# A change to a kernel

A Trainium2 kernel in raw Bass. Each change is traced through the code before it is run; then its result is given, and at the end why.

## The inputs

The reference program's inputs, by name, type and shape:

~~~text
L0_attn_x: float32 [8, 256, 128]
L0_attn_Wq: float32 [128, 128]
L0_attn_Wk: float32 [128, 128]
L0_attn_Wv: float32 [128, 128]
L0_ffn_Wg: float32 [128, 8]
L0_ffn_W1: float32 [8, 128, 512]
L0_ffn_b1: float32 [8, 512]
L0_ffn_W2: float32 [8, 512, 128]
L0_ffn_b2: float32 [8, 128]
L0_c: float32 [8, 128]
L0_wmod: float32 [128, 768]
L1_attn_W_qkv: float32 [384, 128]
L1_attn_b_qkv: float32 [384]
L1_attn_W_out: float32 [128, 128]
L1_attn_b_out: float32 [128]
L1_ffn_Wr: float32 [128, 8]
L1_ffn_br: float32 [8]
L1_ffn_W1: float32 [8, 128, 512]
L1_ffn_b1: float32 [8, 512]
L1_ffn_W2: float32 [8, 512, 128]
L1_ffn_b2: float32 [8, 128]
L1_c: float32 [8, 128]
L1_wmod: float32 [128, 768]
~~~

## The kernel

This version passes the check below. Parts that the changes do not touch are left out, as marked.

~~~python
import math
from contextlib import ExitStack
import concourse.bass as bass
from concourse import mybir
ALU = mybir.AluOpType
ACT = mybir.ActivationFunctionType
AX_X = mybir.AxisListType.X
F32 = mybir.dt.float32
BF16 = mybir.dt.bfloat16
I32 = mybir.dt.int32
P = 128
B = 8
T = 256
D = 128
N = B * T
NT = N // P
TB = T // P
E = 8
FF = 512
FC = FF // P
HEADS = 16
HD = D // HEADS
HP = HEADS // 2
BL = 64
NB = T // BL
VW = 2 * HD + 1
TOPK = 2
CAP = (N * 2 // E, math.ceil(1.2 * N / E))
NJ = [-(-c // P) for c in CAP]
ROWS = N + 4 * P
BITS = 30
ATT_SCALE = float(D) ** -0.5
LOC_SCALE = float(HD) ** -0.5
EPS = 1e-5
NEG = -1e30
LOOK = 3
def adaln_moe_kernel(nc, a, out):
    with ExitStack() as ctx:
        def sb(name, shape, dt=F32):
            return ctx.enter_context(nc.sbuf_tensor(name, shape, dt))
        def sem(name):
            return ctx.enter_context(nc.semaphore(name))
        bank = [ctx.enter_context(nc.psum_tensor(f"bank{i}", [P, 512], F32)) for i in range(8)]
        h_dram = [nc.dram_tensor(f"h_rows{l}", [ROWS, D], F32).ap() for l in range(2)]
        y_dram = [nc.dram_tensor(f"y_rows{l}", [ROWS, D], F32).ap() for l in range(2)]
        mod_dram = [nc.dram_tensor(f"mod_rows{l}", [B, 4 * D], F32).ap() for l in range(2)]
        ident = sb("ident", [P, P])
# ... lines 48 to 50 left out
        same = sb("same", [P, P], BF16)
        before = sb("before", [P, P], BF16)
        causal = sb("causal", [P, 3 * P])
        iota_row = sb("iota_row", [P, P], BF16)
        tile_no = sb("tile_no", [P, E, NT], BF16)
        part_no = sb("part_no", [P, 1])
        spare = sb("spare", [P, 4])
        nspare = sb("nspare", [P, 4])
        minus_half = sb("minus_half", [P, TB])
        head_mask = sb("head_mask", [P, HEADS])
        zeros = sb("zeros", [P, 4, D])
        vec_rows = sb("vec_rows", [P, P])
        vec_cols = sb("vec_cols", [P, P])
        B1C, BQC, CC = (0, E * FC), 2 * E * FC, (2 * E * FC + 3, 2 * E * FC + 3 + B)
        wmod = [sb(f"wmod{l}", [D, 6 * D]) for l in range(2)]
        w_att = sb("w_att", [D, 3, D])
        w_qkv = sb("w_qkv", [P, 3, D])
        w_qkvT = sb("w_qkvT", [D, 3, D])
        w_out = sb("w_out", [P, D])
        w_outT = sb("w_outT", [D, D])
        w_outT2 = sb("w_outT2", [D // 2, 2, D])
        b_out = sb("b_out", [P, D])
        bo_row = sb("bo_row", [P, D])
# ... lines 74 to 84 left out
        GA, SB_, CB, GB = range(4)
# ... lines 86 to 104 left out
        arena = sb("arena", [P, 2 * NB * HP * 2 * BL])
        q_mask = arena[:, :].rearrange("p (a n h k q) -> p a n h k q", a=2, n=NB, h=HP, k=2)
        hid = arena[:, 0:4096].rearrange("p (a c t) -> p a c t", a=2, c=FC)
        onehot = arena[:, 4096:6144].bitcast(BF16).rearrange("p (a i t) -> p a i t", a=2, i=NT)
        xg = arena[:, 6144:6144 + LOOK * 512].rearrange("p (a j d) -> p a j d", a=LOOK, j=4)
        v_grp = sb("v_grp", [P, 2, NB, 2, HP // 2, VW])
        o_blk = sb("o_blk", [P, 2, D // 2])
# ... lines 112 to 117 left out
        top8 = sb("top8", [P, NT, E])
        val = sb("val", [P, E, NT])
        valT = sb("valT", [P, P])
        junk = sb("junk", [P, P])
        cand = sb("cand", [P, 1], I32)
        cand_x = sb("cand_x", [P, 1], I32)
        step_i = sb("step_i", [P, BITS + 1], I32)
        step_f = sb("step_f", [P, BITS + 1])
        clear = sb("clear", [P, 1], I32)
        count = sb("count", [P, 1], BF16)
        cnt2 = sb("cnt2", [P, 2])
        cnt_b = sb("cnt_b", [P, 2, P], BF16)
        thr_b = sb("thr_b", [P, P])
        above = sb("above", [P, P], BF16)
        equal = sb("equal", [P, P], BF16)
        room = sb("room", [P, P])
        pos = sb("pos", [P, P])
        fits = sb("fits", [P, P])
        chosen = sb("chosen", [P, P])
        hi = sb("hi", [P, P])
        lo = sb("lo", [P, E, NT])
        gate_p = sb("gate_p", [P, 3, P], BF16)
        gate_r = sb("gate_r", [P, 2, P])
        slot_rhs = sb("slot_rhs", [P, P, 6, 4], BF16)
        slot = sb("slot", [P, 2, 6, 4])
        row_f = sb("row_f", [P, 2, 4])
        row_g = sb("row_g", [P, 2, 4])
# ... lines 145 to 151 left out
        s_wmod_in = sem("s_wmod_in")
        s_watt_in = sem("s_watt_in")
        s_wqkv_in = sem("s_wqkv_in")
        s_vec_in = sem("s_vec_in")
        s_bout_in = sem("s_bout_in")
# ... lines 157 to 166 left out
        s_scat = sem("s_scat")
        s_x_out = sem("s_x_out")
        s_zero_set = sem("s_zero_set")
        s_const_set = sem("s_const_set")
        s_vecT_done = sem("s_vecT_done")
        s_vecT_ready = sem("s_vecT_ready")
        s_ec_ready = sem("s_ec_ready")
# ... lines 174 to 178 left out
        s_wT_done = sem("s_wT_done")
        s_wT_ready = sem("s_wT_ready")
        s_bo_done = sem("s_bo_done")
        s_mv_ready = [sem(f"s_mv_ready{i}") for i in range(4)]
        s_rstd_ready = [sem(f"s_rstd_ready{i}") for i in range(4)]
        s_z_ready = sem("s_z_ready")
        s_tz_done = sem("s_tz_done")
# ... lines 186 to 193 left out
        s_qk_ready = sem("s_qk_ready")
        s_v_ready = sem("s_v_ready")
# ... lines 196 to 218 left out
        s_ex_in = sem("s_ex_in")
        s_ex_ready = sem("s_ex_ready")
        s_val_ready = sem("s_val_ready")
        s_valT_done = sem("s_valT_done")
        s_count_ready = sem("s_count_ready")
        s_total_done = sem("s_total_done")
        s_thr_ready = sem("s_thr_ready")
        s_thrT_done = sem("s_thrT_done")
        s_mask_ready = sem("s_mask_ready")
        s_prefix_done = sem("s_prefix_done")
        s_hot_ready = sem("s_hot_ready")
        s_slot_done = sem("s_slot_done")
# ... lines 231 to 238 left out
        s_dve_c = sem("s_dve_c")
# ... lines 240 to 243 left out
            def link(ins):
                n[0] += 1
                ins.then_inc(done, 1)
                eng.wait_ge(done, n[0])
# ... lines 248 to 256 left out
        def _(sp):
# ... lines 258 to 263 left out
                         a["L1_attn_b_qkv"].rearrange("(c p) -> c p", p=P)).then_inc(s_vec_in, 16)
            xs = a["L0_attn_x"].rearrange("b (t p) d -> p (b t) d", p=P)
            sp.dma_start(x[:, 0:4, :], xs[:, 0:4, :]).then_inc(s_x_in[0], 16)
            sp.dma_start(wmod[0][:], a["L0_wmod"]).then_inc(s_wmod_in, 16)
            for i, n in enumerate(("Wq", "Wk", "Wv")):
                sp.dma_start(w_att[:, i, :], a[f"L0_attn_{n}"]).then_inc(s_watt_in, 16)
            for q in range(1, 4):
                sp.dma_start(x[:, 4 * q:4 * q + 4, :], xs[:, 4 * q:4 * q + 4, :]).then_inc(s_x_in[q], 16)
            sp.dma_start(wmod[1][:], a["L1_wmod"]).then_inc(s_wmod_in, 16)
            sp.dma_start(w_gate[0][:], a["L0_ffn_Wg"]).then_inc(s_gate_in, 16)
            sp.dma_start(w_gate[1][:], a["L1_ffn_Wr"]).then_inc(s_gate_in, 16)
            sp.dma_start(b_gate[:], a["L1_ffn_br"].rearrange("(o e) -> o e", o=1).partition_broadcast(P)
# ... lines 276 to 318 left out
        def _(pool):
            link = chain(pool, s_pool_c)
            g = nc.gpsimd
            g.memset(zeros[:].rearrange("p a d -> p (a d)"), 0.0).then_inc(s_zero_set, 1)
            link(g.memset(ident[:], 0.0))
            link(g.affine_select(out=ident[:], in_=ident[:], compare_op=ALU.not_equal, fill=1.0, base=0,
                                 pattern=[[-1, P]], channel_multiplier=1))
            g.memset(ones[:], 1.0)
            g.memset(minus_half[:], -0.5)
            link(g.memset(ones_b[:], 1.0))
            g.iota(iota_row[:], [[1, P]], base=0, channel_multiplier=0, allow_small_or_imprecise_dtypes=True)
            g.iota(tile_no[:], [[0, E], [1, NT]], base=0, channel_multiplier=0, allow_small_or_imprecise_dtypes=True)
            g.iota(part_no[:], [[0, 1]], base=0, channel_multiplier=1, allow_small_or_imprecise_dtypes=True)
            g.iota(spare[:], [[P, 4]], base=N, channel_multiplier=1, allow_small_or_imprecise_dtypes=True)
            g.iota(nspare[:], [[-P, 4]], base=-N, channel_multiplier=-1, allow_small_or_imprecise_dtypes=True)
            for k in range(BITS):
                g.memset(step_f[:, k:k + 1], float(2 ** (BITS - 1 - k)))
            g.memset(step_f[:, BITS:BITS + 1], 0.0)
            link(g.memset(v_grp[:].rearrange("p a n h j c -> p (a n h j c)"), 0.0))
            for k in range(2):
                link(g.memset(v_grp[BL * k:BL * k + BL, :, :, k, :, 2 * HD:VW].rearrange("p a n j c -> p (a n) (j c)"),
# ... lines 340 to 355 left out
            link(g.affine_select(out=head_mask[:], in_=head_mask[:], compare_op=ALU.is_ge, fill=0.0, base=HD - 1,
                                 pattern=[[HD, HEADS]], channel_multiplier=-1))
            g.memset(ones[:, 0:1], 1.0).then_inc(s_const_set, 1)
            def pow_(u):
                n, b = u // B, u % B
                pool.wait_ge(s_mv_ready[n], b + 1)
                g.tensor_tensor(rstd[:, n, TB * b:TB * b + TB], var_eps[:, n, TB * b:TB * b + TB],
                                minus_half[:], ALU.pow).then_inc(s_rstd_ready[n], 1)
            def h2_(l, b):
                u = B * l + b
                pool.wait_ge(s_z2_ready, u + 1)
                if u >= 2:
                    pool.wait_ge(s_h2_out[b % 2], 16 * (u // 2))
                if u >= 2:
                    pool.wait_ge(s_t2_done, u - 1)
                pool.wait_ge(s_mod_in[l], 16)
                hb = h2[:, b % 2]
                cb = mod_b[l][:, b:b + 1, CB, :].to_broadcast([P, TB, D])
                sh = mod_b[l][:, b:b + 1, SB_, :].to_broadcast([P, TB, D])
                link(g.tensor_tensor(z2[:, b % 2], z2[:, b % 2], cb, ALU.mult))
                g.tensor_tensor(hb, z2[:, b % 2], sh, ALU.add).then_inc(s_h2_ready, 1)
# ... lines 377 to 386 left out
            def gather(l, e):
                if e == 0:
                    pool.wait_ge(s_h2_out[0], 16 * B // 2 * (l + 1))
                    pool.wait_ge(s_h2_out[1], 16 * B // 2 * (l + 1))
                    pool.wait_ge(s_zero_y, 16 * 2 * (1 + ROWS // (4 * P)))
                pool.wait_ge(s_idx_ready, E * l + e + 1)
                if E * l + e >= LOOK:
                    pool.wait_ge(s_tg_done, E * l + e + 1 - LOOK)
                for j in range(NJ[l]):
                    m = slot_rows(l, j)
                    g.indirect_dma_start(out=xg[0:m, e % LOOK, j, :], out_offset=None, in_=h_dram[l],
                                         in_offset=bass.IndirectOffsetOnAxis(ap=row_idx[0:m, e, j:j + 1], axis=0)
                                         ).then_inc(s_gath[e % LOOK], 16)
            def scatter(l, e):
                pool.wait_ge(s_o_ready, E * l + e + 1)
                if E * l + e >= 1:
                    pool.wait_ge(s_scat, 16 * scat_count(l, e))
                for j in range(NJ[l]):
                    m = slot_rows(l, j)
                    g.indirect_dma_start(out=y_dram[l],
                                         out_offset=bass.IndirectOffsetOnAxis(ap=row_idx[0:m, e, j:j + 1], axis=0),
                                         in_=o_e[0:m, e % 2, j, :], in_offset=None, compute_op=ALU.add
                                         ).then_inc(s_scat, 16)
            for st in range(B + 6):
                if 0 <= st - 5 < B:
                    h2_(0, st - 5)
                if 0 <= st - 4 < B:
                    pow_(B + st - 4)
                if 0 <= st < B:
                    pow_(st)
            for e in range(-LOOK, E):
                if e + LOOK < E:
                    gather(0, e + LOOK)
                if e >= 0:
                    scatter(0, e)
            for st in range(B + 6):
                if 0 <= st - 5 < B:
                    h2_(1, st - 5)
# ... lines 425 to 427 left out
                    qm_(st - 1)
                if 0 <= st - 4 < B:
                    pow_(3 * B + st - 4)
            for e in range(-LOOK, E):
                if e + LOOK < E:
                    gather(1, e + LOOK)
                if e >= 0:
                    scatter(1, e)
        @block.scalar
        def _(act):
            g = nc.scalar
            link = chain(act, s_act_c)
            act.wait_ge(s_vecT_ready, 1)
            g.activation(silu_t[:], vec_cols[:, CC[0]:CC[0] + 2 * B].rearrange("p (l b) -> p l b", l=2),
                         ACT.Exp, scale=-1.0).then_inc(s_ec_ready, 1)
# ... lines 443 to 478 left out
            def h2T_(u):
                act.wait_ge(s_t2_done, u + 1)
                if u >= 2:
                    act.wait_ge(s_lg_done, u - 1)
                g.copy(h2T[:, u % 2, :], bank[7][:, 0:T]).then_inc(s_h2T_ready, 1)
            def experts(l, fn):
                for e in range(-1, E):
                    u = E * l + e + 1
                    if e + 1 < E:
                        w = CAP[l]
                        act.wait_ge(s_tg_done, u + 1)
                        if u >= 2:
                            act.wait_ge(s_f1_done, FC * (u - 1))
                        g.copy(xgT[:, (e + 1) % 2, 0:w], bank[6][:, 0:w]).then_inc(s_xgT_ready, 1)
                        if u >= 2:
                            act.wait_ge(s_f2_done, u - 1)
                        for c in range(FC):
                            act.wait_ge(s_f1_done, FC * u + c + 1)
                            k = B1C[l] + FC * (e + 1) + c
                            g.activation(hid[:, (e + 1) % 2, c, 0:w], bank[c % 2][:, 0:w], fn,
                                         bias=vec_cols[:, k:k + 1]).then_inc(s_hid_ready, 1)
            for st in range(B + 6):
# ... lines 501 to 510 left out
                if 0 <= st - 5 < B:
                    h2T_(st - 5)
            act.wait_ge(s_lg_ready, B)
            g.activation(ex[:], lg[:], ACT.Exp, scale=-1.0).then_inc(s_ex_ready, 1)
            experts(0, ACT.Gelu)
            def vg_(b):
                act.wait_ge(s_lv_done, b + 1)
                if b >= 2:
                    act.wait_ge(s_lpv_done, NB * (b - 1))
                for k in range(2):
                    r = slice(BL * k, BL * k + BL)
# ... lines 522 to 559 left out
        def _(pe):
            g = nc.tensor
            def transposes(dst, srcs):
                c = 0
                for src in srcs:
                    m, k = src.shape[1], src.shape[0]
                    ins = g.transpose(dst[0:m, c:c + k], src, ident[0:k, 0:k])
                    c += k
                return ins
            pe.wait_ge(s_const_set, 1)
            pe.wait_ge(s_vec_in, 16 * 5)
            rows = CC[1] + B
            transposes(bank[0], [vec_rows[0:rows, :]]).then_inc(s_vecT_done, 1)
# ... lines 573 to 646 left out
            def search(l):
                pe.wait_ge(s_val_ready, l + 1)
                transposes(bank[0], [val[:].rearrange("p e i -> p (e i)")]).then_inc(s_valT_done, 1)
                for k in range(BITS):
                    pe.wait_ge(s_count_ready, BITS * l + k + 1)
                    g.matmul(bank[2][:, 0:1], same[:], count[:], start=True, stop=True).then_inc(s_total_done, 1)
                pe.wait_ge(s_thr_ready, l + 1)
                transposes(bank[3], [thr_b[:]]).then_inc(s_thrT_done, 1)
                pe.wait_ge(s_mask_ready, l + 1)
                pb = bank[0]
                for k, m in enumerate((above, equal)):
                    c = pb[:, k * P:(k + 1) * P]
                    g.matmul(c, upper[:], m[:], start=True, stop=False)
                    g.matmul(c, cnt_b[:, k, :], before[:], start=False, stop=True)
                g.matmul(pb[:, 2 * P:3 * P], cnt_b[:, 0, :], same[:], start=True, stop=True
                         ).then_inc(s_prefix_done, 1)
            def slots(l, e):
                u = E * l + e
                pe.wait_ge(s_hot_ready, u + 1)
                if u >= 2:
                    pe.wait_ge(s_slot_free, u - 1)
                for i in range(NT):
                    ins = g.matmul(bank[4 + e % 2][:, 0:24], onehot[:, e % 2, i, :],
                                   slot_rhs[:, e * NT + i].rearrange("p q j -> p (q j)"),
                                   start=(i == 0), stop=(i == NT - 1))
                ins.then_inc(s_slot_done, 1)
            def tg(l, e):
                u = E * l + e
                r = e % LOOK
                before_ = sum(NJ[ll] for ll in range(l + 1) for ee in range(E)
                              if ee % LOOK == r and (ll < l or ee <= e))
                pe.wait_ge(s_gath[r], 16 * before_)
                if u >= 1:
                    pe.wait_ge(s_xgT_ready, u)
                transposes(bank[6], [xg[0:slot_rows(l, j), r, j, :] for j in range(NJ[l])]).then_inc(s_tg_done, 1)
            def f1(l, e):
                u = E * l + e
                pe.wait_ge(s_w1_in[l], 16)
                pe.wait_ge(s_xgT_ready, u + 1)
                for c in range(FC):
                    if FC * u + c >= 2:
                        pe.wait_ge(s_hid_ready, FC * u + c - 1)
                    g.matmul(bank[c % 2][:, 0:CAP[l]], w1[l][:, e, c * P:(c + 1) * P], xgT[:, e % 2, 0:CAP[l]],
                             start=True, stop=True).then_inc(s_f1_done, 1)
            def f2(l, e):
                u = E * l + e
                pe.wait_ge(s_w2_in[l], 16)
                if u >= 2:
                    pe.wait_ge(s_o_ready, u - 1)
                pe.wait_ge(s_hid_ready, FC * (u + 1))
                for j in range(NJ[l]):
                    m = slot_rows(l, j)
                    for c in range(FC):
                        ins = g.matmul(bank[2 + e % 2][0:m, j * D:(j + 1) * D], hid[:, e % 2, c, j * P:j * P + m],
                                       w2[l][:, e, c, :], start=(c == 0), stop=(c == FC - 1))
                ins.then_inc(s_f2_done, 1)
            def experts(l):
                for e in range(-LOOK, E):
                    if 0 <= e + 1 < E:
                        tg(l, e + 1)
                        f1(l, e + 1)
                    if e + LOOK < E:
                        slots(l, e + LOOK)
                    if e >= 0:
                        f2(l, e)
            for st in range(B + 5):
                if 0 <= st - 5 < B:
                    t2(0, st - 5)
# ... lines 715 to 723 left out
                    tz(st)
                if 0 <= st - 2 < B:
                    tp(st - 2)
            pe.wait_ge(s_wqkv_in, 32)
            pe.wait_ge(s_qk_ready, B)
            pe.wait_ge(s_v_ready, B)
            transposes(bank[2], [w_qkv[:, i, :] for i in range(3)] + [w_out[:]]).then_inc(s_wT_done, 1)
            transposes(bank[3], [w_out[:, 0:D // 2], w_out[:, D // 2:D]]).then_inc(s_wT_done, 1)
            pe.wait_ge(s_wT_ready, 1)
            g.matmul(bank[1][:, 0:D], vec_cols[:, BQC + 2:BQC + 3].to_broadcast([P, P]), w_outT[:],
                     start=True, stop=True).then_inc(s_bo_done, 1)
            search(0)
            experts(0)
            def k_(b):
# ... lines 738 to 819 left out
        def _(dve):
# ... lines 821 to 913 left out
            def values_sigmoid():
                dve.wait_ge(s_ex_ready, 1)
                link(g.tensor_scalar(ex[:], ex[:], 1.0, None, ALU.add))
                link(g.reciprocal(val[:].rearrange("p e i -> p i e"), ex[:]))
# ... lines 918 to 943 left out
                link(g.scalar_tensor_tensor(out=val[:].rearrange("p e i -> p i e"), in0=tmp_a[:], scalar=-1.0,
                                            in1=ex[:], op0=ALU.add, op1=ALU.add))
            def search(l):
                g.memset(junk[:, 0:1], 0.0).then_inc(s_val_ready, 1)
                if l == 0:
                    link(g.tensor_copy(step_i[:], step_f[:]))
                link(g.tensor_copy(cand[:], step_i[:, 0:1]))
                dve.wait_ge(s_valT_done, l + 1)
                link(g.tensor_copy(valT[:], bank[0][:, 0:P]))
                thr = cand[:].bitcast(F32)
                for k in range(BITS):
                    g.tensor_scalar(junk[:], valT[:], thr, None, ALU.is_ge, ALU.add, accum_out=count[:]
                                    ).then_inc(s_count_ready, 1)
                    link(g.tensor_tensor(cand_x[:], cand[:], step_i[:, k + 1:k + 2], ALU.bitwise_xor))
                    dve.wait_ge(s_total_done, BITS * l + k + 1)
                    link(g.tensor_scalar(clear[:], bank[2][:, 0:1], float(CAP[l]), step_f[:, k:k + 1],
                                         ALU.is_lt, ALU.mult))
                    link(g.tensor_tensor(cand[:], cand_x[:], clear[:], ALU.bitwise_xor))
                g.tensor_scalar(thr_b[:], ones[:], thr, None, ALU.mult).then_inc(s_thr_ready, 1)
                link(g.tensor_scalar(junk[:], valT[:], thr, None, ALU.is_gt, ALU.add, accum_out=cnt2[:, 0:1]))
                link(g.tensor_scalar(junk[:], valT[:], thr, None, ALU.is_equal, ALU.add, accum_out=cnt2[:, 1:2]))
                for k in range(2):
                    g.tensor_scalar(cnt_b[:, k, :], ones_b[:], cnt2[:, k:k + 1], None, ALU.mult)
                v2 = val[:].rearrange("p e i -> p (e i)")
                link(g.tensor_copy(gate_p[:, 0, :], v2))
                link(g.tensor_tensor(gate_r[:, 0, :], v2, gate_p[:, 0, :], ALU.subtract))
                link(g.tensor_copy(gate_p[:, 1, :], gate_r[:, 0, :]))
                link(g.tensor_tensor(gate_r[:, 1, :], gate_r[:, 0, :], gate_p[:, 1, :], ALU.subtract))
                link(g.tensor_copy(gate_p[:, 2, :], gate_r[:, 1, :]))
                dve.wait_ge(s_thrT_done, l + 1)
                g.tensor_tensor(above[:], v2, bank[3][:, 0:P], ALU.is_gt)
                g.tensor_tensor(equal[:], v2, bank[3][:, 0:P], ALU.is_equal).then_inc(s_mask_ready, 1)
                dve.wait_ge(s_prefix_done, l + 1)
                n_above, n_equal = bank[0][:, 0:P], bank[0][:, P:2 * P]
                link(g.tensor_scalar(room[:], bank[0][:, 2 * P:3 * P], -1.0, float(CAP[l]), ALU.mult, ALU.add))
                link(g.tensor_tensor(pos[:], n_equal, room[:], ALU.min))
                link(g.tensor_tensor(fits[:], n_equal, room[:], ALU.is_lt))
                link(g.tensor_tensor(pos[:], n_above, pos[:], ALU.add))
                link(g.tensor_tensor(chosen[:], equal[:], fits[:], ALU.mult))
                link(g.tensor_tensor(chosen[:], chosen[:], above[:], ALU.add))
                link(g.tensor_scalar(hi[:], pos[:], float(P), None, ALU.is_ge))
                for k in (2, 3):
                    link(g.scalar_tensor_tensor(out=hi[:], in0=pos[:], scalar=float(k * P), in1=hi[:],
                                                op0=ALU.is_ge, op1=ALU.add))
                link(g.scalar_tensor_tensor(out=lo[:].rearrange("p e i -> p (e i)"), in0=hi[:], scalar=-float(P),
                                            in1=pos[:], op0=ALU.mult, op1=ALU.add))
                for j in range(4):
                    ins = g.scalar_tensor_tensor(out=slot_rhs[:, :, 0, j], in0=hi[:], scalar=float(j), in1=chosen[:],
                                                 op0=ALU.is_equal, op1=ALU.mult)
                link(ins)
                g.tensor_scalar(slot_rhs[:, :, 1, :], slot_rhs[:, :, 0, :], part_no[:, 0:1], None, ALU.mult)
                cols = [tile_no[:].rearrange("p e i -> p (e i)")] + [gate_p[:, k, :] for k in range(3)]
                for k, c in enumerate(cols):
                    ins = g.tensor_tensor(slot_rhs[:, :, 2 + k, :], slot_rhs[:, :, 0, :],
                                          c.unsqueeze(2).to_broadcast([P, P, 4]), ALU.mult)
                link(ins)
            def onehots(l, e):
                u = E * l + e
                if u >= 2:
                    dve.wait_ge(s_slot_done, u - 1)
                for i in range(NT):
                    ins = g.tensor_scalar(onehot[:, e % 2, i, :], iota_row[:], lo[:, e, i:i + 1], None, ALU.is_equal)
                ins.then_inc(s_hot_ready, 1)
            def slot_info(l, e):
                u = E * l + e
                k = e % 2
                dve.wait_ge(s_slot_done, u + 1)
                if l == 1:
                    dve.wait_ge(s_scat, 16 * scat_count(l, 0))
# ... lines 1013 to 1040 left out
                                          ALU.mult)
                ins.then_inc(s_o_ready, 1)
            def experts(l):
                for e in range(-LOOK, E):
                    if e + LOOK < E:
                        onehots(l, e + LOOK)
                        slot_info(l, e + LOOK)
                    if e >= 0:
                        expert_out(l, e)
            for st in range(B + 6):
                if st == 1:
                    modulation()
# ... lines 1053 to 1063 left out
                    lg_(0, st - 5)
                if 0 <= st - 3 < B:
                    layer_stats(B + st - 3)
            dve.wait_ge(s_wT_done, 2)
            g.tensor_copy(w_qkvT[:].rearrange("p k d -> p (k d)"), bank[2][:, 0:3 * D])
            g.tensor_copy(w_outT2[:].rearrange("p k d -> p (k d)"), bank[3][0:D // 2, 0:2 * D])
            g.tensor_copy(w_outT[:], bank[2][:, 3 * D:4 * D]).then_inc(s_wT_ready, 1)
            dve.wait_ge(s_bo_done, 1)
            dve.wait_ge(s_bout_in, 16)
            g.tensor_tensor(bo_row[:], bank[1][:, 0:D], b_out[:], ALU.add)
            values_sigmoid()
            search(0)
            experts(0)
            def lqk_(b):
                dve.wait_ge(s_qkv_done, B + b + 1)
                if b >= 2:
                    dve.wait_ge(s_ls_done, NB * (b - 1))
# ... lines 1081 to 1143 left out
_OUT = ((B, T, D), "float32")
def kernel(**inputs):
# ... lines 1146 to 1151 left out
    for name, value in inputs.items():
        arr = _np.ascontiguousarray(value)
        arrays[f"in_{name}"] = arr
        aps[name] = nc.dram_tensor(f"in_{name}", arr.shape, _mybir.dt.from_np(arr.dtype), kind="ExternalInput").ap()
    out = nc.dram_tensor("out_x", _OUT[0], _mybir.dt.from_np(_np.dtype(_OUT[1])), kind="ExternalOutput").ap()
# ... lines 1157 to 1160 left out
~~~

## The check

Each version is built for the chip and then run in the instruction-level simulator with its race detector on. The run must end, and the outputs must be finite and agree with the reference within bounds. A version can fail by a data race, a semaphore race, a deadlock, NaN or inf, wrong values, a read of memory that it has not written, or a refusal by the build. The simulator fills memory that was never written with NaN and refuses most reads of bytes that still belong to an earlier tile.

## Change 1, to the kernel above

~~~diff
--- before.py
+++ after.py
@@ -28,7 +28,8 @@
 CAP = (N * 2 // E, math.ceil(1.2 * N / E))
 NJ = [-(-c // P) for c in CAP]
 ROWS = N + 4 * P
-BITS = 30
+ROUNDS = 15
+TRY = 3
 ATT_SCALE = float(D) ** -0.5
 LOC_SCALE = float(HD) ** -0.5
 EPS = 1e-5
@@ -51,9 +52,8 @@
         same = sb("same", [P, P], BF16)
         before = sb("before", [P, P], BF16)
         causal = sb("causal", [P, 3 * P])
-        iota_row = sb("iota_row", [P, P], BF16)
-        tile_no = sb("tile_no", [P, E, NT], BF16)
-        part_no = sb("part_no", [P, 1])
+        iota_t = sb("iota_t", [P, P, NT], BF16)
+        hi_no = sb("hi_no", [P, 4])
         spare = sb("spare", [P, 4])
         nspare = sb("nspare", [P, 4])
         minus_half = sb("minus_half", [P, TB])
@@ -62,7 +62,8 @@
         vec_rows = sb("vec_rows", [P, P])
         vec_cols = sb("vec_cols", [P, P])
         B1C, BQC, CC = (0, E * FC), 2 * E * FC, (2 * E * FC + 3, 2 * E * FC + 3 + B)
-        wmod = [sb(f"wmod{l}", [D, 6 * D]) for l in range(2)]
+        wmod_2 = sb("wmod_2", [D, 2, 6 * D])
+        wmod = [wmod_2[:, l, :] for l in range(2)]
         w_att = sb("w_att", [D, 3, D])
         w_qkv = sb("w_qkv", [P, 3, D])
         w_qkvT = sb("w_qkvT", [D, 3, D])
@@ -105,7 +106,7 @@
         arena = sb("arena", [P, 2 * NB * HP * 2 * BL])
         q_mask = arena[:, :].rearrange("p (a n h k q) -> p a n h k q", a=2, n=NB, h=HP, k=2)
         hid = arena[:, 0:4096].rearrange("p (a c t) -> p a c t", a=2, c=FC)
-        onehot = arena[:, 4096:6144].bitcast(BF16).rearrange("p (a i t) -> p a i t", a=2, i=NT)
+        onehot = arena[:, 4096:6144].bitcast(BF16).rearrange("p (a t i) -> p a t i", a=2, i=NT)
         xg = arena[:, 6144:6144 + LOOK * 512].rearrange("p (a j d) -> p a j d", a=LOOK, j=4)
         v_grp = sb("v_grp", [P, 2, NB, 2, HP // 2, VW])
         o_blk = sb("o_blk", [P, 2, D // 2])
@@ -119,12 +120,14 @@
         val = sb("val", [P, E, NT])
         valT = sb("valT", [P, P])
         junk = sb("junk", [P, P])
-        cand = sb("cand", [P, 1], I32)
-        cand_x = sb("cand_x", [P, 1], I32)
-        step_i = sb("step_i", [P, BITS + 1], I32)
-        step_f = sb("step_f", [P, BITS + 1])
+        cand = sb("cand", [P, TRY], I32)
+        cand_x = sb("cand_x", [P, TRY], I32)
+        step_i = sb("step_i", [P, ROUNDS + 1, TRY], I32)
+        step_f = sb("step_f", [P, ROUNDS + 1, TRY])
+        fails = sb("fails", [P, TRY])
+        clear_f = sb("clear_f", [P, 1])
         clear = sb("clear", [P, 1], I32)
-        count = sb("count", [P, 1], BF16)
+        count = sb("count", [P, TRY], BF16)
         cnt2 = sb("cnt2", [P, 2])
         cnt_b = sb("cnt_b", [P, 2, P], BF16)
         thr_b = sb("thr_b", [P, P])
@@ -134,11 +137,11 @@
         pos = sb("pos", [P, P])
         fits = sb("fits", [P, P])
         chosen = sb("chosen", [P, P])
-        hi = sb("hi", [P, P])
-        lo = sb("lo", [P, E, NT])
-        gate_p = sb("gate_p", [P, 3, P], BF16)
+        hi = sb("hi", [P, E, NT])
+        lo = sb("lo", [P, E, NT], BF16)
+        aux = sb("aux", [P, P, 5], BF16)
         gate_r = sb("gate_r", [P, 2, P])
-        slot_rhs = sb("slot_rhs", [P, P, 6, 4], BF16)
+        slot_rhs = wmod_2[:].rearrange("p l k -> p (l k)").bitcast(BF16).rearrange("p (t q j) -> p t q j", q=6, j=4)
         slot = sb("slot", [P, 2, 6, 4])
         row_f = sb("row_f", [P, 2, 4])
         row_g = sb("row_g", [P, 2, 4])
@@ -167,6 +170,7 @@
         s_scat = sem("s_scat")
         s_x_out = sem("s_x_out")
         s_zero_set = sem("s_zero_set")
+        s_ident_set = sem("s_ident_set")
         s_const_set = sem("s_const_set")
         s_vecT_done = sem("s_vecT_done")
         s_vecT_ready = sem("s_vecT_ready")
@@ -179,6 +183,7 @@
         s_wT_done = sem("s_wT_done")
         s_wT_ready = sem("s_wT_ready")
         s_bo_done = sem("s_bo_done")
+        s_bo_ready = sem("s_bo_ready")
         s_mv_ready = [sem(f"s_mv_ready{i}") for i in range(4)]
         s_rstd_ready = [sem(f"s_rstd_ready{i}") for i in range(4)]
         s_z_ready = sem("s_z_ready")
@@ -219,6 +224,8 @@
         s_ex_in = sem("s_ex_in")
         s_ex_ready = sem("s_ex_ready")
         s_val_ready = sem("s_val_ready")
+        s_step_set = sem("s_step_set")
+        s_gate_ready = sem("s_gate_ready")
         s_valT_done = sem("s_valT_done")
         s_count_ready = sem("s_count_ready")
         s_total_done = sem("s_total_done")
@@ -264,12 +271,12 @@
                          a["L1_attn_b_qkv"].rearrange("(c p) -> c p", p=P)).then_inc(s_vec_in, 16)
             xs = a["L0_attn_x"].rearrange("b (t p) d -> p (b t) d", p=P)
             sp.dma_start(x[:, 0:4, :], xs[:, 0:4, :]).then_inc(s_x_in[0], 16)
-            sp.dma_start(wmod[0][:], a["L0_wmod"]).then_inc(s_wmod_in, 16)
+            sp.dma_start(wmod[0], a["L0_wmod"]).then_inc(s_wmod_in, 16)
             for i, n in enumerate(("Wq", "Wk", "Wv")):
                 sp.dma_start(w_att[:, i, :], a[f"L0_attn_{n}"]).then_inc(s_watt_in, 16)
             for q in range(1, 4):
                 sp.dma_start(x[:, 4 * q:4 * q + 4, :], xs[:, 4 * q:4 * q + 4, :]).then_inc(s_x_in[q], 16)
-            sp.dma_start(wmod[1][:], a["L1_wmod"]).then_inc(s_wmod_in, 16)
+            sp.dma_start(wmod[1], a["L1_wmod"]).then_inc(s_wmod_in, 16)
             sp.dma_start(w_gate[0][:], a["L0_ffn_Wg"]).then_inc(s_gate_in, 16)
             sp.dma_start(w_gate[1][:], a["L1_ffn_Wr"]).then_inc(s_gate_in, 16)
             sp.dma_start(b_gate[:], a["L1_ffn_br"].rearrange("(o e) -> o e", o=1).partition_broadcast(P)
@@ -319,21 +326,20 @@
         def _(pool):
             link = chain(pool, s_pool_c)
             g = nc.gpsimd
+            link(g.memset(ident[:], 0.0))
+            g.affine_select(out=ident[:], in_=ident[:], compare_op=ALU.not_equal, fill=1.0, base=0,
+                            pattern=[[-1, P]], channel_multiplier=1).then_inc(s_ident_set, 1)
+            link(g.memset(minus_half[:], -0.5))
             g.memset(zeros[:].rearrange("p a d -> p (a d)"), 0.0).then_inc(s_zero_set, 1)
-            link(g.memset(ident[:], 0.0))
-            link(g.affine_select(out=ident[:], in_=ident[:], compare_op=ALU.not_equal, fill=1.0, base=0,
-                                 pattern=[[-1, P]], channel_multiplier=1))
             g.memset(ones[:], 1.0)
-            g.memset(minus_half[:], -0.5)
             link(g.memset(ones_b[:], 1.0))
-            g.iota(iota_row[:], [[1, P]], base=0, channel_multiplier=0, allow_small_or_imprecise_dtypes=True)
-            g.iota(tile_no[:], [[0, E], [1, NT]], base=0, channel_multiplier=0, allow_small_or_imprecise_dtypes=True)
-            g.iota(part_no[:], [[0, 1]], base=0, channel_multiplier=1, allow_small_or_imprecise_dtypes=True)
+            g.iota(iota_t[:], [[1, P], [0, NT]], base=0, channel_multiplier=0, allow_small_or_imprecise_dtypes=True)
+            g.iota(hi_no[:], [[1, 4]], base=-64, channel_multiplier=0, allow_small_or_imprecise_dtypes=True)
+            g.iota(aux[:, :, 0], [[0, P]], base=0, channel_multiplier=1, allow_small_or_imprecise_dtypes=True)
+            g.iota(aux[:, :, 1].rearrange("p (e i) -> p e i", e=E), [[0, E], [1, NT]], base=0, channel_multiplier=0,
+                   allow_small_or_imprecise_dtypes=True)
             g.iota(spare[:], [[P, 4]], base=N, channel_multiplier=1, allow_small_or_imprecise_dtypes=True)
             g.iota(nspare[:], [[-P, 4]], base=-N, channel_multiplier=-1, allow_small_or_imprecise_dtypes=True)
-            for k in range(BITS):
-                g.memset(step_f[:, k:k + 1], float(2 ** (BITS - 1 - k)))
-            g.memset(step_f[:, BITS:BITS + 1], 0.0)
             link(g.memset(v_grp[:].rearrange("p a n h j c -> p (a n h j c)"), 0.0))
             for k in range(2):
                 link(g.memset(v_grp[BL * k:BL * k + BL, :, :, k, :, 2 * HD:VW].rearrange("p a n j c -> p (a n) (j c)"),
@@ -356,6 +362,21 @@
             link(g.affine_select(out=head_mask[:], in_=head_mask[:], compare_op=ALU.is_ge, fill=0.0, base=HD - 1,
                                  pattern=[[HD, HEADS]], channel_multiplier=-1))
             g.memset(ones[:, 0:1], 1.0).then_inc(s_const_set, 1)
+            def steps():
+                for r in range(ROUNDS):
+                    for k in range(TRY):
+                        g.memset(step_f[:, r, k:k + 1], float((TRY - k) * 4 ** (ROUNDS - 1 - r)))
+                g.memset(step_f[:, ROUNDS, :], 0.0).then_inc(s_step_set, 1)
+            def gate_parts(l):
+                pool.wait_ge(s_val_ready, l + 1)
+                if l == 1:
+                    pool.wait_ge(s_slot_done, E)
+                v2 = val[:].rearrange("p e i -> p (e i)")
+                link(g.tensor_copy(aux[:, :, 2], v2))
+                link(g.tensor_tensor(gate_r[:, 0, :], v2, aux[:, :, 2], ALU.subtract))
+                link(g.tensor_copy(aux[:, :, 3], gate_r[:, 0, :]))
+                link(g.tensor_tensor(gate_r[:, 1, :], gate_r[:, 0, :], aux[:, :, 3], ALU.subtract))
+                g.tensor_copy(aux[:, :, 4], gate_r[:, 1, :]).then_inc(s_gate_ready, 1)
             def pow_(u):
                 n, b = u // B, u % B
                 pool.wait_ge(s_mv_ready[n], b + 1)
@@ -408,17 +429,20 @@
                                          in_=o_e[0:m, e % 2, j, :], in_offset=None, compute_op=ALU.add
                                          ).then_inc(s_scat, 16)
             for st in range(B + 6):
+                if st == 4:
+                    steps()
                 if 0 <= st - 5 < B:
                     h2_(0, st - 5)
                 if 0 <= st - 4 < B:
                     pow_(B + st - 4)
                 if 0 <= st < B:
                     pow_(st)
-            for e in range(-LOOK, E):
-                if e + LOOK < E:
-                    gather(0, e + LOOK)
-                if e >= 0:
-                    scatter(0, e)
+            gate_parts(0)
+            for st in range(E + 5):
+                if 0 <= st - 5 < E:
+                    scatter(0, st - 5)
+                if 0 <= st < E:
+                    gather(0, st)
             for st in range(B + 6):
                 if 0 <= st - 5 < B:
                     h2_(1, st - 5)
@@ -428,11 +452,12 @@
                     qm_(st - 1)
                 if 0 <= st - 4 < B:
                     pow_(3 * B + st - 4)
-            for e in range(-LOOK, E):
-                if e + LOOK < E:
-                    gather(1, e + LOOK)
-                if e >= 0:
-                    scatter(1, e)
+            gate_parts(1)
+            for st in range(E + 5):
+                if 0 <= st - 5 < E:
+                    scatter(1, st - 5)
+                if 0 <= st < E:
+                    gather(1, st)
         @block.scalar
         def _(act):
             g = nc.scalar
@@ -512,6 +537,12 @@
                     h2T_(st - 5)
             act.wait_ge(s_lg_ready, B)
             g.activation(ex[:], lg[:], ACT.Exp, scale=-1.0).then_inc(s_ex_ready, 1)
+            act.wait_ge(s_wT_done, 2)
+            g.copy(w_outT[:], bank[3][:, 2 * D:3 * D]).then_inc(s_wT_ready, 1)
+            g.copy(w_outT2[:].rearrange("p k d -> p (k d)"), bank[3][0:D // 2, 0:2 * D])
+            g.copy(w_qkvT[:].rearrange("p k d -> p (k d)"), bank[2][:, 0:3 * D]).then_inc(s_wT_ready, 1)
+            act.wait_ge(s_bo_done, 1)
+            g.copy(bo_row[:], bank[1][:, 0:D]).then_inc(s_bo_ready, 1)
             experts(0, ACT.Gelu)
             def vg_(b):
                 act.wait_ge(s_lv_done, b + 1)
@@ -566,7 +597,7 @@
                     ins = g.transpose(dst[0:m, c:c + k], src, ident[0:k, 0:k])
                     c += k
                 return ins
-            pe.wait_ge(s_const_set, 1)
+            pe.wait_ge(s_ident_set, 1)
             pe.wait_ge(s_vec_in, 16 * 5)
             rows = CC[1] + B
             transposes(bank[0], [vec_rows[0:rows, :]]).then_inc(s_vecT_done, 1)
@@ -647,9 +678,9 @@
             def search(l):
                 pe.wait_ge(s_val_ready, l + 1)
                 transposes(bank[0], [val[:].rearrange("p e i -> p (e i)")]).then_inc(s_valT_done, 1)
-                for k in range(BITS):
-                    pe.wait_ge(s_count_ready, BITS * l + k + 1)
-                    g.matmul(bank[2][:, 0:1], same[:], count[:], start=True, stop=True).then_inc(s_total_done, 1)
+                for r in range(ROUNDS):
+                    pe.wait_ge(s_count_ready, ROUNDS * l + r + 1)
+                    g.matmul(bank[2][:, 0:TRY], same[:], count[:], start=True, stop=True).then_inc(s_total_done, 1)
                 pe.wait_ge(s_thr_ready, l + 1)
                 transposes(bank[3], [thr_b[:]]).then_inc(s_thrT_done, 1)
                 pe.wait_ge(s_mask_ready, l + 1)
@@ -660,13 +691,15 @@
                     g.matmul(c, cnt_b[:, k, :], before[:], start=False, stop=True)
                 g.matmul(pb[:, 2 * P:3 * P], cnt_b[:, 0, :], same[:], start=True, stop=True
                          ).then_inc(s_prefix_done, 1)
+                if l == 0:
+                    turn_weights()
             def slots(l, e):
                 u = E * l + e
                 pe.wait_ge(s_hot_ready, u + 1)
                 if u >= 2:
                     pe.wait_ge(s_slot_free, u - 1)
                 for i in range(NT):
-                    ins = g.matmul(bank[4 + e % 2][:, 0:24], onehot[:, e % 2, i, :],
+                    ins = g.matmul(bank[4 + e % 2][:, 0:24], onehot[:, e % 2, :, i],
                                    slot_rhs[:, e * NT + i].rearrange("p q j -> p (q j)"),
                                    start=(i == 0), stop=(i == NT - 1))
                 ins.then_inc(s_slot_done, 1)
@@ -701,14 +734,15 @@
                                        w2[l][:, e, c, :], start=(c == 0), stop=(c == FC - 1))
                 ins.then_inc(s_f2_done, 1)
             def experts(l):
-                for e in range(-LOOK, E):
-                    if 0 <= e + 1 < E:
-                        tg(l, e + 1)
-                        f1(l, e + 1)
-                    if e + LOOK < E:
-                        slots(l, e + LOOK)
-                    if e >= 0:
-                        f2(l, e)
+                for st in range(E + 3):
+                    if 0 <= st < E:
+                        slots(l, st)
+                    if 0 <= st - 2 < E:
+                        tg(l, st - 2)
+                    if 0 <= st - 3 < E:
+                        f2(l, st - 3)
+                    if 0 <= st - 2 < E:
+                        f1(l, st - 2)
             for st in range(B + 5):
                 if 0 <= st - 5 < B:
                     t2(0, st - 5)
@@ -724,14 +758,15 @@
                     tz(st)
                 if 0 <= st - 2 < B:
                     tp(st - 2)
-            pe.wait_ge(s_wqkv_in, 32)
-            pe.wait_ge(s_qk_ready, B)
-            pe.wait_ge(s_v_ready, B)
-            transposes(bank[2], [w_qkv[:, i, :] for i in range(3)] + [w_out[:]]).then_inc(s_wT_done, 1)
-            transposes(bank[3], [w_out[:, 0:D // 2], w_out[:, D // 2:D]]).then_inc(s_wT_done, 1)
-            pe.wait_ge(s_wT_ready, 1)
-            g.matmul(bank[1][:, 0:D], vec_cols[:, BQC + 2:BQC + 3].to_broadcast([P, P]), w_outT[:],
-                     start=True, stop=True).then_inc(s_bo_done, 1)
+            def turn_weights():
+                pe.wait_ge(s_wqkv_in, 32)
+                transposes(bank[2], [w_qkv[:, i, :] for i in range(3)]).then_inc(s_wT_done, 1)
+                transposes(bank[3], [w_out[:, 0:D // 2], w_out[:, D // 2:D], w_out[:]]).then_inc(s_wT_done, 1)
+                pe.wait_ge(s_wT_ready, 1)
+                g.matmul(bank[1][:, 0:D], vec_cols[:, BQC + 2:BQC + 3].to_broadcast([P, P]), w_outT[:],
+                         start=True, stop=True).then_inc(s_bo_done, 1)
+                pe.wait_ge(s_wT_ready, 2)
+                pe.wait_ge(s_bo_ready, 1)
             search(0)
             experts(0)
             def k_(b):
@@ -946,64 +981,66 @@
             def search(l):
                 g.memset(junk[:, 0:1], 0.0).then_inc(s_val_ready, 1)
                 if l == 0:
-                    link(g.tensor_copy(step_i[:], step_f[:]))
-                link(g.tensor_copy(cand[:], step_i[:, 0:1]))
+                    dve.wait_ge(s_step_set, 1)
+                    link(g.tensor_copy(step_i[:].rearrange("p r k -> p (r k)"), step_f[:].rearrange("p r k -> p (r k)")))
+                link(g.tensor_copy(cand[:], step_i[:, 0, :]))
                 dve.wait_ge(s_valT_done, l + 1)
                 link(g.tensor_copy(valT[:], bank[0][:, 0:P]))
-                thr = cand[:].bitcast(F32)
-                for k in range(BITS):
-                    g.tensor_scalar(junk[:], valT[:], thr, None, ALU.is_ge, ALU.add, accum_out=count[:]
-                                    ).then_inc(s_count_ready, 1)
-                    link(g.tensor_tensor(cand_x[:], cand[:], step_i[:, k + 1:k + 2], ALU.bitwise_xor))
-                    dve.wait_ge(s_total_done, BITS * l + k + 1)
-                    link(g.tensor_scalar(clear[:], bank[2][:, 0:1], float(CAP[l]), step_f[:, k:k + 1],
-                                         ALU.is_lt, ALU.mult))
-                    link(g.tensor_tensor(cand[:], cand_x[:], clear[:], ALU.bitwise_xor))
+                thr = cand[:, 0:1].bitcast(F32)
+                for r in range(ROUNDS):
+                    for k in range(TRY):
+                        ins = g.tensor_scalar(junk[:], valT[:], cand[:, k:k + 1].bitcast(F32), None, ALU.is_ge, ALU.add,
+                                              accum_out=count[:, k:k + 1])
+                    ins.then_inc(s_count_ready, 1)
+                    link(g.tensor_tensor(cand_x[:], cand[:, 0:1].to_broadcast([P, TRY]), step_i[:, r + 1, :],
+                                         ALU.bitwise_xor))
+                    dve.wait_ge(s_total_done, ROUNDS * l + r + 1)
+                    link(g.scalar_tensor_tensor(out=fails[:], in0=bank[2][:, 0:TRY], scalar=float(CAP[l]),
+                                                in1=step_f[:, r, TRY - 1:TRY].to_broadcast([P, TRY]),
+                                                op0=ALU.is_lt, op1=ALU.mult, accum_out=clear_f[:]))
+                    link(g.tensor_copy(clear[:], clear_f[:]))
+                    link(g.tensor_tensor(cand[:], cand_x[:], clear[:].to_broadcast([P, TRY]), ALU.bitwise_xor))
                 g.tensor_scalar(thr_b[:], ones[:], thr, None, ALU.mult).then_inc(s_thr_ready, 1)
-                link(g.tensor_scalar(junk[:], valT[:], thr, None, ALU.is_gt, ALU.add, accum_out=cnt2[:, 0:1]))
+                g.tensor_scalar(junk[:], valT[:], thr, None, ALU.is_gt, ALU.add, accum_out=cnt2[:, 0:1])
                 link(g.tensor_scalar(junk[:], valT[:], thr, None, ALU.is_equal, ALU.add, accum_out=cnt2[:, 1:2]))
                 for k in range(2):
                     g.tensor_scalar(cnt_b[:, k, :], ones_b[:], cnt2[:, k:k + 1], None, ALU.mult)
                 v2 = val[:].rearrange("p e i -> p (e i)")
-                link(g.tensor_copy(gate_p[:, 0, :], v2))
-                link(g.tensor_tensor(gate_r[:, 0, :], v2, gate_p[:, 0, :], ALU.subtract))
-                link(g.tensor_copy(gate_p[:, 1, :], gate_r[:, 0, :]))
-                link(g.tensor_tensor(gate_r[:, 1, :], gate_r[:, 0, :], gate_p[:, 1, :], ALU.subtract))
-                link(g.tensor_copy(gate_p[:, 2, :], gate_r[:, 1, :]))
                 dve.wait_ge(s_thrT_done, l + 1)
                 g.tensor_tensor(above[:], v2, bank[3][:, 0:P], ALU.is_gt)
                 g.tensor_tensor(equal[:], v2, bank[3][:, 0:P], ALU.is_equal).then_inc(s_mask_ready, 1)
+                dve.wait_ge(s_mask_ready, l + 1)
                 dve.wait_ge(s_prefix_done, l + 1)
                 n_above, n_equal = bank[0][:, 0:P], bank[0][:, P:2 * P]
                 link(g.tensor_scalar(room[:], bank[0][:, 2 * P:3 * P], -1.0, float(CAP[l]), ALU.mult, ALU.add))
-                link(g.tensor_tensor(pos[:], n_equal, room[:], ALU.min))
+                g.tensor_tensor(pos[:], n_equal, room[:], ALU.min)
                 link(g.tensor_tensor(fits[:], n_equal, room[:], ALU.is_lt))
-                link(g.tensor_tensor(pos[:], n_above, pos[:], ALU.add))
+                g.tensor_tensor(pos[:], n_above, pos[:], ALU.add)
                 link(g.tensor_tensor(chosen[:], equal[:], fits[:], ALU.mult))
+                h2d = hi[:].rearrange("p e i -> p (e i)")
+                g.tensor_scalar(h2d, pos[:], float(P), None, ALU.is_ge)
                 link(g.tensor_tensor(chosen[:], chosen[:], above[:], ALU.add))
-                link(g.tensor_scalar(hi[:], pos[:], float(P), None, ALU.is_ge))
-                for k in (2, 3):
-                    link(g.scalar_tensor_tensor(out=hi[:], in0=pos[:], scalar=float(k * P), in1=hi[:],
+                for k in range(2, NJ[l]):
+                    link(g.scalar_tensor_tensor(out=h2d, in0=pos[:], scalar=float(k * P), in1=h2d,
                                                 op0=ALU.is_ge, op1=ALU.add))
-                link(g.scalar_tensor_tensor(out=lo[:].rearrange("p e i -> p (e i)"), in0=hi[:], scalar=-float(P),
-                                            in1=pos[:], op0=ALU.mult, op1=ALU.add))
-                for j in range(4):
-                    ins = g.scalar_tensor_tensor(out=slot_rhs[:, :, 0, j], in0=hi[:], scalar=float(j), in1=chosen[:],
-                                                 op0=ALU.is_equal, op1=ALU.mult)
-                link(ins)
-                g.tensor_scalar(slot_rhs[:, :, 1, :], slot_rhs[:, :, 0, :], part_no[:, 0:1], None, ALU.mult)
-                cols = [tile_no[:].rearrange("p e i -> p (e i)")] + [gate_p[:, k, :] for k in range(3)]
-                for k, c in enumerate(cols):
-                    ins = g.tensor_tensor(slot_rhs[:, :, 2 + k, :], slot_rhs[:, :, 0, :],
-                                          c.unsqueeze(2).to_broadcast([P, P, 4]), ALU.mult)
-                link(ins)
+                g.scalar_tensor_tensor(out=lo[:].rearrange("p e i -> p (e i)"), in0=h2d, scalar=-float(P),
+                                       in1=pos[:], op0=ALU.mult, op1=ALU.add)
+                link(g.scalar_tensor_tensor(out=h2d, in0=chosen[:], scalar=-64.0, in1=h2d, op0=ALU.mult, op1=ALU.add))
+            def slot_columns(l, e):
+                c = slice(e * NT, (e + 1) * NT)
+                if l == 1:
+                    dve.wait_ge(s_slot_done, E)
+                dve.wait_ge(s_gate_ready, l + 1)
+                link(g.tensor_tensor(slot_rhs[:, c, 0, :], hi[:, e, :].unsqueeze(2).to_broadcast([P, NT, 4]),
+                                     hi_no[:].unsqueeze(1).to_broadcast([P, NT, 4]), ALU.is_equal))
+                link(g.tensor_tensor(slot_rhs[:, c, 1:6, :], slot_rhs[:, c, 0:1, :].to_broadcast([P, NT, 5, 4]),
+                                     aux[:, c, :].unsqueeze(3).to_broadcast([P, NT, 5, 4]), ALU.mult))
             def onehots(l, e):
                 u = E * l + e
                 if u >= 2:
                     dve.wait_ge(s_slot_done, u - 1)
-                for i in range(NT):
-                    ins = g.tensor_scalar(onehot[:, e % 2, i, :], iota_row[:], lo[:, e, i:i + 1], None, ALU.is_equal)
-                ins.then_inc(s_hot_ready, 1)
+                g.tensor_tensor(onehot[:, e % 2], iota_t[:], lo[:, e, :].unsqueeze(1).to_broadcast([P, P, NT]),
+                                ALU.is_equal).then_inc(s_hot_ready, 1)
             def slot_info(l, e):
                 u = E * l + e
                 k = e % 2
@@ -1041,12 +1078,17 @@
                                           ALU.mult)
                 ins.then_inc(s_o_ready, 1)
             def experts(l):
-                for e in range(-LOOK, E):
-                    if e + LOOK < E:
-                        onehots(l, e + LOOK)
-                        slot_info(l, e + LOOK)
-                    if e >= 0:
-                        expert_out(l, e)
+                for st in range(E + 5):
+                    if st == 0:
+                        slot_columns(l, 0)
+                    if 0 <= st < E:
+                        onehots(l, st)
+                    if 0 <= st - 5 < E:
+                        expert_out(l, st - 5)
+                    if 0 <= st + 1 < E:
+                        slot_columns(l, st + 1)
+                    if 0 <= st < E:
+                        slot_info(l, st)
             for st in range(B + 6):
                 if st == 1:
                     modulation()
@@ -1064,16 +1106,12 @@
                     lg_(0, st - 5)
                 if 0 <= st - 3 < B:
                     layer_stats(B + st - 3)
-            dve.wait_ge(s_wT_done, 2)
-            g.tensor_copy(w_qkvT[:].rearrange("p k d -> p (k d)"), bank[2][:, 0:3 * D])
-            g.tensor_copy(w_outT2[:].rearrange("p k d -> p (k d)"), bank[3][0:D // 2, 0:2 * D])
-            g.tensor_copy(w_outT[:], bank[2][:, 3 * D:4 * D]).then_inc(s_wT_ready, 1)
-            dve.wait_ge(s_bo_done, 1)
-            dve.wait_ge(s_bout_in, 16)
-            g.tensor_tensor(bo_row[:], bank[1][:, 0:D], b_out[:], ALU.add)
             values_sigmoid()
             search(0)
             experts(0)
+            dve.wait_ge(s_bo_ready, 1)
+            dve.wait_ge(s_bout_in, 16)
+            g.tensor_tensor(bo_row[:], bo_row[:], b_out[:], ALU.add)
             def lqk_(b):
                 dve.wait_ge(s_qkv_done, B + b + 1)
                 if b >= 2:
~~~

### Trace

1. Hunks in order.
 - Constants: `BITS` becomes `ROUNDS = 15`, `TRY = 3`.
 - Buffers: `iota_t`, `hi_no`, `aux`, `fails`, `clear_f` are new. `iota_row`, `tile_no`, `part_no`, `gate_p` go. `cand`, `count`, `step_*` widen. `lo` becomes BF16. `onehot` becomes `[a, t, i]`. `slot_rhs` aliases `wmod_2`.
 - Semaphores: `s_ident_set`, `s_bo_ready`, `s_step_set`, `s_gate_ready`.
 - Pool: setup is reordered, `steps()` and `gate_parts` are new, gather/scatter are restaged.
 - Scalar: copies from banks 1, 2, 3 are added.
 - PE: first wait, search width, `turn_weights`, expert order.
 - DVE: search, `slot_columns`, `onehots`, expert order; the weight copies leave.

2. Does the radix-4 search give the same threshold? `step_f[r,k] = (3-k)*4**(14-r)`. Round 0 holds 3·2^28, 2·2^28 and 2^28, so bits 29 and 28 are tried together. Round 14 holds 3, 2, 1, and row 15 is 0. The count of failing candidates f is 0 to 3, and `clear_f` becomes f·4^(14-r) if `accum_out` sums. `cand[:, 0:1]` carries base|3s, and 3 xor f equals 3−f, the accepted digit. For f=1 at r=0, 3·2^28 xor 2^28 = 2·2^28; the xor with `step_i[:, 1, :]` gives the next three trials. After r=14, step row 15 is zero, so `cand[:, 0:1]` is the final threshold. Every float has at most two significant bits, so the I32 copies are exact although values pass 2^24. The Trainium skill does not say how `scalar_tensor_tensor` accumulates; a sum is the reading under which this code works.

3. Search handshake. The third `tensor_scalar` increments `s_count_ready`; VectorE is a strict FIFO, so columns 0 and 1 are written too. PE waits `ROUNDS * l + r + 1`: 1, 8 at r=7, 15, then 16 to 30 for l=1. It writes `bank[2][:, 0:3]`. DVE waits the same number on `s_total_done`. The next matmul cannot overwrite bank 2 early, because the next count follows a `link` on the reader. `count` is rewritten only after `s_total_done`. Counts are at most 128, exact in BF16.

4. Hazards without a link on DVE. Three `tensor_scalar` ops write `junk` back to back, and the `lo` operation reads `h2d` just before the next operation rewrites it. Is this a race? `junk` is never read, and the `lo` case is write-after-read at the same elements. The Trainium skill describes a Vector instruction's start as held behind the earlier pipe flush, with stale reads being the danger for read-after-write. Neither pair is read-after-write. Read-after-write cases: `pos` is read after the link on `fits`; the second `pos` after the link on `chosen`; `h2d` after the link on the second `chosen`. A later instruction's completion covers the earlier one. This remains the least certain point for the race detector.

5. `step_f`: 45 memsets on Pool, then the last row increments `s_step_set`; DVE waits 1 before reading. `steps()` runs at st=4, ahead of any dependency on the search. No cycle.

6. PE now waits only on `s_ident_set`. Who orders `same`, `before`, `upper` before PE reads them? In `search`, PE waits `s_val_ready`. That follows `s_ex_ready`, whose Exp follows `s_lg_ready` and the `h2T_` chain, so Pool's h2 work precedes it. In Pool's stream that work follows the constants and contains links. Earlier PE work is partly left out and is not guessed at.

7. `slot_rhs` over `wmod_2`: 2·768·4 = 6144 bytes; 128·24·2 = 6144 bytes. The first write is in `slot_columns(0,0)`, after DVE waited on PE's search matmuls, which PE issues after the stage loop. Modulation's body is left out; `modulation()` is called once, at st=1, before the search. No printed late read of `wmod` exists.

8. `aux` columns 0 and 1 are iota values up to 127 and 15, exact in BF16. Columns 2 to 4 come from `gate_parts`, columns 2 and 3 each linked before its reader there. `slot_rhs` columns 1:6 pair with part, tile, and three gate parts, the old order. DVE waits `s_gate_ready` l+1. For l=1, Pool waits `s_slot_done` ≥ 8, which follows every l=0 `slot_columns`. `val` is rewritten in layer 1 only after DVE passed `s_gate_ready` 1.

9. `hi`/`lo` values. CAP is 512 and 308, NJ is 4 and 3. For l=0, pos ≤ 512, hi ≤ 3, lo ≤ 128, exact in BF16; 128 matches nothing. For l=1, `range(2, 3)` gives hi ≤ 2, enough for 308. Chosen tokens get hi−64, matching `hi_no` −64..−61; unchosen hi stays 0..3 and matches none.

10. Operand forms. The second `slot_columns` operation has three free dims, [16,5,4], with zero steps in inputs; this fits the 3-D patterns. All start at partition 0. `onehot[:, e % 2, :, i]` is a stationary operand of 128 columns at step 16 elements, inside the permitted column-step range.

11. `turn_weights`. The removed waits on `s_qk_ready` and `s_v_ready` guarded banks; DVE and Scalar have passed their stage loops before `s_val_ready`, so their reads of banks 0 to 3 are over. Bank 3 was last read by the mask ops, and PE waited `s_mask_ready`. Bank 3 gets columns 0–127 and 128–255 on 64 partitions, and 256–383 on 128; the three copies match. PE waits `s_wT_ready` 1, writes bank 1, then waits 2 and `s_bo_ready`, so f1 and f2 cannot overwrite early. Bank 0 is rewritten by f1 only after `slots(0,0)` waited for onehots that follow the prefix reads. DVE adds `b_out` after `s_bo_ready` and `s_bout_in`.

12. Expert staging. PE at st: slots(st), tg(st−2), f2(st−3), f1(st−2). First trips: st=0 slots(0), st=2 slots(2), tg(0), f1(0). At st=5: slots(5), tg(3), f2(2), f1(3). f2(2) needs `s_o_ready` 1, which is `expert_out(0)` at DVE st=5; that needs f2(0) from PE st=3. DVE reaches it after `slot_info(4)`, which needs slots(4) at PE st=4. Pool gather(5) follows scatter(0) and needs tg(2), PE st=4. The last trip, PE st=10, does f2(7) needing `expert_out(5)` at DVE st=10, after f2(5) at PE st=8. No cycle. f1(3) finds hid(2) produced, because f2(2), just before it on PE, waits `s_hid_ready` 12.

13. `slot_info` now runs four experts ahead of `expert_out` rather than three. Their gate buffer lies in left-out lines; `row_idx` is indexed by `e`, so that visible part is safe.

14. Weighing: no certain fault was found. The riskiest new access is `slot_rhs` written over `wmod_2`, closed by `dve.wait_ge(s_total_done, ...)` after PE's earlier work. Remaining doubt lies in the unlinked DVE pairs and the accumulator of `scalar_tensor_tensor`. The forecast is a pass.

Verdict before the run: it passes the check (chance of passing: 73 in 100).

### Result

The version failed with a data race.

~~~text
RaceCondition: Single-core race (core 0)
WRITE(junk) without proper synchronization with prior op WRITE(junk) which is DVE instruction #217, but this WRITE is only synchronized with DVE instructions through #216.
Prior Instruction I-4213 : DVE TensorScalarPtr wait:S[s_dve_c]>=74 out=[dt.float32@junk_set:[[128, 128], [1, 128]], dt.bfloat16@count_set:[[3, 128], [1, 1]]] in=[dt.float32@valT_set:[[128, 128], [1, 128]], dt.float32@cand_set:[[3, 128], [1, 1]]] op0=AluOpType.is_ge reverse0=False op1=AluOpType.add reverse1=False apply_transpose=False is_tensor_scalar_addr=False is_scalar_tensor_tensor=False is_tensor_tensor_scan=False negate_second_output=False 
Current Instruction I-4214 : DVE TensorScalarPtr out=[dt.float32@junk_set:[[128, 128], [1, 128]], dt.bfloat16@count_set+1:[[3, 128], [1, 1]]] in=[dt.float32@valT_set:[[128, 128], [1, 128]], dt.float32@cand_set+1:[[3, 128], [1, 1]]] op0=AluOpType.is_ge reverse0=False op1=AluOpType.add reverse1=False apply_transpose=False is_tensor_scalar_addr=False is_scalar_tensor_tensor=False is_tensor_tensor_scan=False negate_second_output=False 
~~~

## Trying a fix

The message names two writes of `junk`: prior DVE instruction #217 (I-4213), which fills `count` column 0, and I-4214, which fills column 1 and is synchronized only through #216. Change 1 set this off with its `for k in range(TRY)` loop: three operations share one full output, and only the third signals. Step 4 dismissed the pair because `junk` is never read, but two pending writes still need order. After the loop, the unlinked `is_gt` operation and the `is_equal` one repeat the slip. The repair can supply separate outputs or waits; separate outputs keep the three counts unlinked. Rounds are already ordered through `s_total_done`. The `lo` operation reads `h2d` with no wait before its rewrite; its dropped link is restored too, as a precaution.

~~~diff
--- before.py
+++ after.py
@@ -121,4 +121,5 @@
         valT = sb("valT", [P, P])
         junk = sb("junk", [P, P])
+        tries = sb("tries", [P, TRY, P])
         cand = sb("cand", [P, TRY], I32)
         cand_x = sb("cand_x", [P, TRY], I32)
@@ -990,5 +991,5 @@
                 for r in range(ROUNDS):
                     for k in range(TRY):
-                        ins = g.tensor_scalar(junk[:], valT[:], cand[:, k:k + 1].bitcast(F32), None, ALU.is_ge, ALU.add,
+                        ins = g.tensor_scalar(tries[:, k, :], valT[:], cand[:, k:k + 1].bitcast(F32), None, ALU.is_ge, ALU.add,
                                               accum_out=count[:, k:k + 1])
                     ins.then_inc(s_count_ready, 1)
@@ -1002,5 +1003,5 @@
                     link(g.tensor_tensor(cand[:], cand_x[:], clear[:].to_broadcast([P, TRY]), ALU.bitwise_xor))
                 g.tensor_scalar(thr_b[:], ones[:], thr, None, ALU.mult).then_inc(s_thr_ready, 1)
-                g.tensor_scalar(junk[:], valT[:], thr, None, ALU.is_gt, ALU.add, accum_out=cnt2[:, 0:1])
+                g.tensor_scalar(tries[:, 0, :], valT[:], thr, None, ALU.is_gt, ALU.add, accum_out=cnt2[:, 0:1])
                 link(g.tensor_scalar(junk[:], valT[:], thr, None, ALU.is_equal, ALU.add, accum_out=cnt2[:, 1:2]))
                 for k in range(2):
@@ -1024,6 +1025,6 @@
                     link(g.scalar_tensor_tensor(out=h2d, in0=pos[:], scalar=float(k * P), in1=h2d,
                                                 op0=ALU.is_ge, op1=ALU.add))
-                g.scalar_tensor_tensor(out=lo[:].rearrange("p e i -> p (e i)"), in0=h2d, scalar=-float(P),
-                                       in1=pos[:], op0=ALU.mult, op1=ALU.add)
+                link(g.scalar_tensor_tensor(out=lo[:].rearrange("p e i -> p (e i)"), in0=h2d, scalar=-float(P),
+                                            in1=pos[:], op0=ALU.mult, op1=ALU.add))
                 link(g.scalar_tensor_tensor(out=h2d, in0=chosen[:], scalar=-64.0, in1=h2d, op0=ALU.mult, op1=ALU.add))
             def slot_columns(l, e):
~~~

Each count of a round now has its own output, the two counts after the search differ in theirs, and every reuse follows a wait. `tries` takes 1536 bytes a partition, less than the roughly 2 KB that change 1 freed. Hidden risks remain: `accum_out` of `scalar_tensor_tensor` may not add, left-out early users may have relied on PE's old wait for `s_const_set`, and the gate buffer is unseen. A pass is more likely than not. Chance of passing: 66 in 100.

The patched version passed the check.

The run confirms that separate outputs end the refused overlap: the patch cures that fault and keeps each group of counts unlinked. It does not show that the `lo` link is needed. That pair is a read followed by a write, which the message does not concern, so the link adds order and gives up an overlap that change 1 opened. The `is_gt` edit was not tested alone, and the patched version was not run on a chip.

## Why change 1 failed

The rule comes from the message: two DVE writes of the same bytes need a completion wait or an explicit drain between them; queue order is not enough, even when no printed line reads the bytes. In the earlier kernel each round had one such write, then `link(...)` on later operations and the wait on `s_total_done`. Each `cnt2` count had its own link. Either write order leaves the counts unchanged, so, as far as the printed lines show, only the checker objects and the patch changes no value that is used.

The trace in hindsight. Step 4 met the exact place: "Three `tensor_scalar` ops write `junk` back to back". It answered with "`junk` is never read" and with the claim that an instruction is held behind the earlier pipe flush. That answers whether the values come out right. The check also fails on "a data race", and two unordered writes of the same bytes need no reader for that.

The cited hold is also too broad. The Trainium skill's VectorE page says an instruction that is not held starts earlier, and holding depends on start quadrants, which all match here. The printed code gave a hint: the old `cnt2` counts had a `link` on each, although their only shared output was `junk`.

Step 4 called the `lo` case a write-after-read, which it is; the patched version links it. Step 4 did not list the unlinked `cnt2` pair, which also writes the whole of `junk` twice. Step 14 kept the unlinked pairs only as a remaining doubt, called `slot_rhs` over `wmod_2` the riskiest new access, then forecast a pass.

To carry over. When a single accumulating operation becomes several in a row, or a link between two is dropped, check their discarded main outputs as well as their accumulators: DVE writes of the same bytes of one scratch buffer with no completion wait or explicit drain between them are a race to this checker even if nobody reads it.
